# A change to a kernel

A Trainium2 kernel in Tile for eight cores. Each change is traced through the code before it is run; then its result is given, and at the end why.

## The inputs

From the reference program:

~~~python
kernel_name = 'mk_seq_preln_d1_jaxref_r8_29f8b2'
~~~

The reference program's inputs, by name, type and shape, before any split over the cores:

~~~text
L0_attn_x: bfloat16 [32, 256, 128]
L0_attn_in_proj_w: bfloat16 [512, 128]
L0_attn_conv_w: bfloat16 [256, 256, 4]
L0_attn_conv_b: bfloat16 [256]
L0_attn_dt_w: bfloat16 [256, 256]
L0_attn_dt_b: bfloat16 [256]
L0_attn_A_log: bfloat16 [256, 16]
L0_attn_D: bfloat16 [256]
L0_attn_B_w: bfloat16 [16, 256]
L0_attn_C_w: bfloat16 [16, 256]
L0_attn_out_w: bfloat16 [128, 256]
L0_ffn_sg_w: bfloat16 [256, 128]
L0_ffn_su_w: bfloat16 [256, 128]
L0_ffn_sd_w: bfloat16 [128, 256]
L0_ffn_router_w: bfloat16 [8, 128]
L0_ffn_routing_bias: bfloat16 [8]
L0_ffn_wg: bfloat16 [8, 256, 128]
L0_ffn_wu: bfloat16 [8, 256, 128]
L0_ffn_wd: bfloat16 [8, 128, 256]
~~~

## The kernel

This version passes the check below.

~~~python
import contextlib
import concourse.bass as bass
from concourse import mybir
from concourse.masks import make_identity
F32 = mybir.dt.float32
FR = mybir.dt.float32r
BF = mybir.dt.bfloat16
F16 = mybir.dt.float16
ALU = mybir.AluOpType
ACT = mybir.ActivationFunctionType
ENG = mybir.EngineType
PSUM = bass.MemoryType.PSUM
DRAM = bass.MemoryType.DRAM
GB = (1, 1, 1, 1)
B0 = (0, 1, 2, 3)
NG = len(GB)
S = 256
NS = 16
LOOK = 14
def input_shard_spec():
    return {"L0_attn_x": (("core_a", "core_b", "hbm"), None, None)}
def kernel(tc, ins, outs):
    nc = tc.nc
    out = outs[0]
    g_ = lambda n: ins["L0_attn_" + n]
    f_ = lambda n: ins["L0_ffn_" + n]
    x = g_("x")
    st = contextlib.ExitStack()
    with st:
        cp = st.enter_context(tc.tile_pool(name="const", bufs=1))
        wp = st.enter_context(tc.tile_pool(name="work", bufs=3))
        dp = st.enter_context(tc.tile_pool(name="dram", bufs=1, space=DRAM))
        psy = st.enter_context(tc.tile_pool(name="psy", bufs=1, space=PSUM))
        psb = st.enter_context(tc.tile_pool(name="psb", bufs=3, space=PSUM))
        psa = st.enter_context(tc.tile_pool(name="psa", bufs=1, space=PSUM))
        psm = st.enter_context(tc.tile_pool(name="psm", bufs=3, space=PSUM))
        def ps(name="pm", dt=F32, n=512):
            return psm.tile([128, n], dt, name=name, tag="pm")
        xs = [cp.tile([128, GB[g], 2, 128], BF, name=f"xs{g}") for g in range(NG)]
        def load_x(g):
            nc.sync.dma_start(out=xs[g][:].rearrange("k b p d -> k b (p d)"),
                              in_=x[B0[g]:B0[g] + GB[g]].rearrange("b (k p) d -> k b (p d)", p=2))
        cwb = wp.tile([128, 2, 2, 1024], BF, name="cwb", tag="wb", bufs=1)
        cw = cwb[:, 0]
        win = cp.tile([128, 4, 128], BF, name="win")
        dtw = cp.tile([128, 2, 256], BF, name="dtw")
        bcw = cp.tile([16, 2, 256], BF, name="bcw")
        alog = cp.tile([128, 2, NS], BF, name="alog")
        vec = cp.tile([128, 3, 2], BF, name="vec")
        outw = cp.tile([128, 256], BF, name="outw")
        rwn = cp.tile([8, 128], BF, name="rwn")
        rb = cp.tile([128, 8], BF, name="rb")
        wgT = cp.tile([128, 9, 256], BF, name="wgT")
        wuT = cp.tile([128, 9, 256], BF, name="wuT")
        wdT = cp.tile([128, 2, 9 * 128], BF, name="wdT")
        cwsrc = g_("conv_w")[:, :, :].rearrange("(o p) i k -> p o (i k)", p=128)
        nc.scalar.dma_start(out=cwb[:, 0, 0], in_=cwsrc[:, 0])
        nc.sync.dma_start(out=cwb[:, 0, 1], in_=cwsrc[:, 1])
        nc.scalar.dma_start(out=win[:], in_=g_("in_proj_w")[:, :].rearrange("(o p) d -> p o d", p=128))
        load_x(0)
        nc.scalar.dma_start(out=dtw[:], in_=g_("dt_w")[:, :].rearrange("(o p) i -> p o i", p=128))
        nc.sync.dma_start(out=bcw[:, 0], in_=g_("B_w")[:, :])
        nc.sync.dma_start(out=bcw[:, 1], in_=g_("C_w")[:, :])
        with nc.allow_non_contiguous_dma(reason="small"):
            for i, n in enumerate(("conv_b", "dt_b", "D")):
                nc.gpsimd.dma_start(out=vec[:, i, :], in_=g_(n)[:].rearrange("(o p) -> p o", p=128))
        nc.sync.dma_start(out=alog[:], in_=g_("A_log")[:, :].rearrange("(o p) n -> p o n", p=128))
        def ffn_loads():
            for g in range(1, NG):
                load_x(g)
            nc.sync.dma_start(out=outw[:], in_=g_("out_w")[:, :])
            nc.sync.dma_start(out=rwn[:], in_=f_("router_w")[:, :])
            nc.sync.dma_start(out=rb[:], in_=f_("routing_bias")[:].unsqueeze(0).to_broadcast([128, 8]))
            nc.sync.dma_start_transpose(out=wgT[:, 8], in_=f_("sg_w")[:, :])
            nc.sync.dma_start_transpose(out=wuT[:, 8], in_=f_("su_w")[:, :])
            nc.sync.dma_start_transpose(out=wdT[:, :, 1024:1152], in_=f_("sd_w")[:, :])
            for w_, dst in (("wg", wgT), ("wu", wuT)):
                nc.sync.dma_start_transpose(out=dst[:, 0:8].rearrange("p e i -> p (e i)"), in_=f_(w_)[:, :, :].flatten_outer_dims())
            nc.sync.dma_start_transpose(out=wdT[:, :, 0:1024], in_=f_("wd")[:, :, :].flatten_outer_dims())
        def late_loads():
            yield
            yield
            yield from clear_scratch(1)
            yield from clear_scratch(0)
        idf = cp.tile([128, 128], F32, name="idf")
        make_identity(nc, idf[:])
        idb = cp.tile([128, 128], BF, name="idb")
        idh = cp.tile([128, 128], F16, name="idh")
        idr = cp.tile([128, 128], FR, name="idr")
        nc.vector.tensor_copy(idb[:], idf[:])
        nc.vector.tensor_copy(idr[:], idf[:])
        nc.vector.tensor_copy(idh[:], idf[:])
        ones1 = cp.tile([128, 512], BF, name="ones1")
        nc.vector.memset(ones1[:], 1.0)
        eps1 = cp.tile([128, 128], BF, name="eps1")
        nc.vector.memset(eps1[:], 1e-6 / 128)
        nhalf = cp.tile([128, 4], F32, name="nhalf")
        nc.gpsimd.memset(nhalf[:], -0.5)
        xT = [cp.tile([128, GB[g], S + 4], FR, name=f"xT{g}") for g in range(NG)]
        for g in range(NG):
            nc.gpsimd.memset(xT[g][:].bitcast(F32), 0.0)
        vecf = cp.tile([128, 3, 2], F32, name="vecf")
        nc.vector.tensor_copy(vecf[:], vec[:])
        dtb2 = cp.tile([128, 2], F32, name="dtb2")
        nc.vector.tensor_scalar(out=dtb2[:], in0=vecf[:, 1], scalar1=0.5, scalar2=None, op0=ALU.mult)
        A = cp.tile([128, 2, NS], F32, name="A")
        nc.scalar.activation(A[:], alog[:], ACT.Exp)
        nc.vector.tensor_scalar(out=A[:], in0=A[:], scalar1=-0.5, scalar2=None, op0=ALU.mult)
        diagD = cp.tile([128, 2, 128], FR, name="diagD")
        cwT = cwb[:, 1].rearrange("p a (k o) -> p a k o", k=4)
        Wc = cp.tile([128, 4, 256], FR, name="Wc")
        dtwT = cp.tile([128, 2, 256], FR, name="dtwT")
        wzT = cp.tile([128, 256], FR, name="wzT")
        bT = cp.tile([128, 2, 16], FR, name="bT")
        cT = cp.tile([128, 2, 128], FR, name="cT")
        nc.gpsimd.memset(cT[:].bitcast(F32), 0.0)
        def prep_mamba():
            cwv = cw.rearrange("p o (i k) -> p o i k", k=4)
            for it in range(2):
                pt = ps("pt", BF, 1024)
                for o in range(2):
                    for k in range(4):
                        c = (k * 2 + o) * 128
                        nc.tensor.transpose(pt[:, c:c + 128], cwv[:, o, it * 128:(it + 1) * 128, k], idb[:])
                d = cwT[:, it].rearrange("p k o -> p (k o)")
                nc.scalar.copy(out=d[:, 0:512], in_=pt[:, 0:512])
                nc.vector.tensor_copy(d[:, 512:1024], pt[:, 512:1024])
            for kk in range(2):
                pc = ps()
                for k2 in range(2):
                    k = kk * 2 + k2
                    for it in range(2):
                        nc.tensor.matmul(pc[:, k2 * 256:(k2 + 1) * 256], lhsT=win[:, it, :], rhs=cwT[:, it, k, :],
                                         start=(it == 0), stop=(it == 1))
                d = Wc[:, kk * 2:kk * 2 + 2].rearrange("p k o -> p (k o)")
                if kk == 0:
                    nc.scalar.copy(out=d, in_=pc[:])
                else:
                    nc.vector.tensor_copy(d, pc[:])
        def prep_mamba2():
            pt = ps("pt", BF, 1024)
            for it in range(2):
                for o in range(2):
                    c = (it * 2 + o) * 128
                    nc.tensor.transpose(pt[:, c:c + 128], dtw[:, o, it * 128:(it + 1) * 128], idb[:])
            for it in range(2):
                for s in range(2):
                    c = 512 + (it * 2 + s) * 16
                    nc.tensor.transpose(pt[:, c:c + 16], bcw[:, s, it * 128:(it + 1) * 128], idb[0:16, 0:16])
            nc.vector.tensor_copy(dtwT[:].rearrange("p a b -> p (a b)"), pt[:, 0:512])
            bcv = pt[:, 512:576].rearrange("p (a s n) -> p a s n", a=2, s=2)
            nc.scalar.copy(out=bT[:], in_=bcv[:, :, 0, :])
            nc.scalar.copy(out=cT[:, :, 0:16], in_=bcv[:, :, 1, :])
        def prep_z():
            pt = ps("pt", BF, 1024)
            for o in range(2):
                nc.tensor.transpose(pt[:, o * 128:128 + o * 128], win[:, 2 + o, :], idb[:])
            nc.scalar.copy(out=wzT[:], in_=pt[:, 0:256])
            for o in range(2):
                nc.vector.tensor_scalar(out=diagD[:, o, :], in0=idf[:], scalar1=vecf[:, 2, o:o + 1], scalar2=None, op0=ALU.mult)
        outwT = cp.tile([128, 2, 128], FR, name="outwT")
        rwT = cp.tile([128, 8], F32, name="rwT")
        def prep_ffn():
            pt = ps("pt", BF, 1024)
            for it in range(2):
                nc.tensor.transpose(pt[:, it * 128:it * 128 + 128], outw[:, it * 128:it * 128 + 128], idb[:])
            nc.tensor.transpose(pt[:, 256:264], rwn[:], idb[0:8, 0:8])
            yield
            nc.scalar.mul(out=outwT[:].rearrange("p a b -> p (a b)"), in_=pt[:, 0:256], mul=0.5)
            nc.scalar.copy(out=rwT[:], in_=pt[:, 256:264])
            yield
        TT = [GB[g] * S for g in range(NG)]
        u = [cp.tile([128, 2, TT[g]], FR, name=f"u{g}") for g in range(NG)]
        dt = [cp.tile([128, 2, TT[g]], F32, name=f"dt{g}") for g in range(NG)]
        sz = [cp.tile([128, 2, TT[g]], F32, name=f"sz{g}") for g in range(NG)]
        dtuT = [cp.tile([128, 2 * GB[g], 256], FR, name=f"dtuT{g}") for g in range(NG)]
        BT = [cp.tile([128, 8, 2, 2], FR, name=f"BT{g}") for g in range(NG)]
        drow = [dp.tile([16, TT[g]], F16, name=f"drow{g}") for g in range(NG)]
        dw = [dp.tile([8, TT[g]], F16, name=f"dw{g}") for g in range(NG)]
        zt = cp.tile([128, 512], F32, name="zt")
        nc.gpsimd.memset(zt[:], 0.0)
        dsc = [dp.tile([128, 32 * 128], F32, name=f"dsc{i}") for i in range(2)]
        def clear_scratch(i):
            for c in range(4):
                nc.sync.dma_start(out=dsc[i][:, 1024 * c:1024 * c + 1024].rearrange("p (c f) -> p c f", c=2),
                                  in_=zt[:].unsqueeze(1).to_broadcast([128, 2, 512]))
                yield
        def scatter_b(g):
            v = dsc[g % 2][:]
            with nc.allow_non_contiguous_dma(reason="diagonal"):
                nc.sync.dma_start(out=bass.AP(v.tensor, v.offset, [[32 * 128 + 1, 128], [128, 32]]),
                                  in_=BT[g][:].rearrange("p q j n -> p (q j n)").bitcast(F32))
        mine = [cp.tile([128, GB[g], 2, 128], BF, name=f"mine{g}") for g in range(NG)]
        Cb = [None] * NG
        ev_all = []
        CQ = 2
        def ln_stats(g, src, name):
            nt = 2 * GB[g]
            stt = wp.tile([128, nt, 6], F32, name=f"st{name}", tag="st")
            mv = wp.tile([128, nt, 2], F32, name=f"mv{name}", tag="mv")
            for i in range(nt):
                nc.vector.bn_stats(out=stt[:, i, :], in_=src(i))
            for i in range(nt):
                nc.vector.bn_aggr(out=mv[:, i, :], in_=stt[:, i, :])
            rs = wp.tile([128, nt], F32, name=f"rs{name}", tag="rs")
            nc.vector.tensor_scalar(out=rs[:], in0=mv[:, :, 1], scalar1=1e-5, scalar2=None, op0=ALU.add)
            nc.gpsimd.tensor_tensor(out=rs[:], in0=rs[:], in1=nhalf[:, 0:nt], op=ALU.pow)
            return mv, rs
        def ln_apply(g, src, dst, st_, eng):
            mv, rs = st_
            for i in range(2 * GB[g]):
                eng.tensor_scalar(out=dst[:, i, :], in0=src(i), scalar1=mv[:, i, 0:1], scalar2=rs[:, i:i + 1],
                                        op0=ALU.subtract, op1=ALU.mult)
        def front_x(g):
            nb, nt = GB[g], 2 * GB[g]
            src = lambda i: xs[g][:, i // 2, i % 2, :]
            st_ = ln_stats(g, src, f"a{g}")
            yield
            xl = wp.tile([128, nt, 128], FR, name=f"xl{g}", tag="xl", bufs=1)
            ln_apply(g, src, xl, st_, nc.gpsimd if g else nc.vector)
            yield
            pt = ps()
            for i in range(nt):
                nc.tensor.matmul(pt[:, i * 128:(i + 1) * 128], lhsT=xl[:, i, :], rhs=idr[:], start=True, stop=True)
            yield
            ptv = pt[:, 0:nt * 128].rearrange("d (b p k) -> d b k p", b=nb, p=2)
            nc.scalar.copy(out=xT[g][:, :, 4:S + 4].rearrange("d b (k p) -> d b k p", p=2), in_=ptv)
        def load_c(g):
            q = len(Cb[g])
            if q < NS // CQ:
                t = wp.tile([128, CQ, TT[g]], F16, name=f"Cb{g}_{q}", tag="Cb", bufs=8)
                nc.sync.dma_start(out=t[:], in_=drow[g][CQ * q:CQ * q + CQ, :].unsqueeze(0).to_broadcast([128, CQ, TT[g]]))
                Cb[g].append(t)
        def front(g):
            nb, nt, T = GB[g], 2 * GB[g], TT[g]
            pus = []
            for o in range(2):
                pu = ps()
                for k in range(4):
                    nc.tensor.matmul(pu[:, 0:T], lhsT=Wc[:, k, o * 128:(o + 1) * 128],
                                     rhs=xT[g][:, :, 1 + k:1 + k + S], start=(k == 0), stop=(k == 3))
                pus.append(pu)
            yield
            for o in range(2):
                nc.scalar.activation(u[g][:, o, :], pus[o][:, 0:T], ACT.Identity, bias=vecf[:, 0, o:o + 1])
            pds = []
            for o in range(2):
                pd = ps()
                for it in range(2):
                    nc.tensor.matmul(pd[:, 0:T], lhsT=dtwT[:, it, o * 128:(o + 1) * 128], rhs=u[g][:, it, :], start=(it == 0), stop=(it == 1))
                pds.append(pd)
            pb = ps()
            for i in range(nt):
                for it in range(2):
                    nc.tensor.matmul(pb[:, i * 16:(i + 1) * 16], lhsT=u[g][:, it, i * 128:(i + 1) * 128], rhs=bT[:, it, :],
                                     start=(it == 0), stop=(it == 1))
            yield
            dth = wp.tile([128, 2, T], F32, name=f"dth{g}", tag="t4", bufs=2)
            for o in range(2):
                nc.scalar.activation(dth[:, o, :], pds[o][:, 0:T], ACT.Tanh, scale=0.5, bias=dtb2[:, o:o + 1])
            nc.scalar.mul(out=BT[g][:].rearrange("p q j n -> p j q n"), in_=pb[:, 0:nt * 16].rearrange("p (j q n) -> p j q n", j=2, n=2), mul=0.5)
            pc = ps()
            for it in range(2):
                nc.tensor.matmul(pc[:, 0:T], lhsT=cT[:, it, :], rhs=u[g][:, it, :], start=(it == 0), stop=(it == 1))
            yield
            nc.vector.tensor_scalar(out=dt[g][:], in0=dth[:], scalar1=1.0, scalar2=2e-4, op0=ALU.add, op1=ALU.max)
            crow = wp.tile([16, T], F16, name=f"crow{g}", tag="th", bufs=3)
            nc.scalar.copy(out=crow[:], in_=pc[0:16, 0:T])
            Cb[g] = []
            if g:
                scatter_b(g)
            else:
                nc.sync.dma_start(out=drow[g][:], in_=crow[:])
                for q in range(8):
                    load_c(g)
            dtu = wp.tile([128, 2, T], FR, name=f"dtu{g}", tag="t4", bufs=2)
            nc.vector.tensor_tensor(out=dtu[:], in0=dt[g][:], in1=u[g][:].bitcast(F32), op=ALU.mult)
            for o in range(2):
                nc.vector.memset(dt[g][:, o].rearrange("p (b t) -> p b t", t=S)[:, :, 0:1], 1e30)
            pts = []
            for h in range(nb):
                pt = ps()
                for i2 in range(2):
                    for o in range(2):
                        c = (i2 * 2 + o) * 128
                        nc.tensor.matmul(pt[:, c:c + 128], lhsT=dtu[:, o, (2 * h + i2) * 128:(2 * h + i2 + 1) * 128], rhs=idr[:],
                                         start=True, stop=True)
                pts.append(pt)
            yield
            for h in range(nb):
                nc.scalar.copy(out=dtuT[g][:, 2 * h:2 * h + 2, :].rearrange("p a d -> p (a d)"), in_=pts[h][:])
            if g:
                nc.sync.dma_start(out=drow[g][:], in_=crow[:])
                yield
        def zpath(g):
            T = TT[g]
            pzs = []
            for o in range(2):
                pz = ps()
                nc.tensor.matmul(pz[:, 0:T], lhsT=wzT[:, o * 128:(o + 1) * 128], rhs=xT[g][:, :, 4:S + 4], start=True, stop=True)
                pzs.append(pz)
            yield
            th = wp.tile([128, 2, T], F32, name="thz", tag="t4", bufs=2)
            for o in range(2):
                nc.scalar.activation(th[:, o], pzs[o][:, 0:T], ACT.Tanh, scale=0.5)
            yield
            for o in range(2):
                nc.vector.scalar_tensor_tensor(out=sz[g][:, o, :], in0=th[:, o], scalar=1.0, in1=pzs[o][:, 0:T], op0=ALU.add, op1=ALU.mult)
            yield
        def units(g):
            return [(g, q, o, b) for q in range(NS // 2) for o in range(2) for b in range(GB[g])]
        allu = [q for g in range(NG) for q in units(g)]
        atile = {}
        def exp_unit(i):
            g, q, o, b = allu[i]
            nb = GB[g]
            if b == 0 and (nb == 2 or o == 0):
                t = wp.tile([128, 2, 2, S], F32, name="a", tag="a", bufs=LOOK // 2 + 1)
                if nb == 2:
                    for j in range(2):
                        nc.scalar.activation(t[:, :, j, :], dt[g][:, o, :].rearrange("p (b t) -> p b t", b=nb), ACT.Exp,
                                             scale=A[:, o, 2 * q + j:2 * q + j + 1])
                    for b2 in range(2):
                        atile[(g, q, o, b2)] = t[:, b2]
                else:
                    for o2 in range(2):
                        for j in range(2):
                            nc.scalar.activation(t[:, o2, j, :], dt[g][:, o2, :], ACT.Exp, scale=A[:, o2, 2 * q + j:2 * q + j + 1])
                        atile[(g, q, o2, 0)] = t[:, o2]
        diag = {}
        Yt = {}
        def diag_unit(g, q):
            t = wp.tile([128, 2, 2, 128], FR, name="diag", tag="diag", bufs=5)
            if g == 0:
                nc.gpsimd.affine_select(out=t[:], in_=BT[g][:, q].bitcast(F32).unsqueeze(3).to_broadcast([128, 2, 2, 128]),
                                        pattern=[[0, 2], [0, 2], [-1, 128]],
                                        compare_op=ALU.is_equal, fill=0.0, base=0, channel_multiplier=1)
            else:
                nc.sync.dma_start(out=t[:].rearrange("p a b t -> p (a b t)").bitcast(F32), in_=dsc[g % 2][:, 512 * q:512 * q + 512])
            diag[(g, q)] = t
        def start_y(g):
            for b in range(GB[g]):
                t = psy.tile([128, 512], F32, name=f"Y{g}_{b}", tag="Y")
                Yt[(g, b)] = t
                for o in range(2):
                    nc.tensor.matmul(t[:, o * S:(o + 1) * S], lhsT=diagD[:, o, :], rhs=u[g][:, o, b * S:(b + 1) * S], start=(o == 0), stop=False,
                                     skip_group_check=True)
        pbt, hct = {}, {}
        DV = lambda i: (i % 3 == 2 if i < 16 else i % 11 == 10) or i >= len(allu) - 2
        def prod_b(i):
            g, q, o, b = allu[i]
            if (g, q) not in diag:
                diag_unit(g, q)
            dg = diag[(g, q)]
            pb = psb.tile([128, 2, 2, 128], F32, name="pb", tag="pb")
            pbt[i] = pb
            nc.tensor.matmul(pb[:], lhsT=eps1[:], rhs=ones1[:], start=True, stop=False, skip_group_check=True)
            for j in range(2):
                nc.tensor.matmul(pb[:, :, j, :], lhsT=dtuT[g][:, 2 * b + j, o * 128:(o + 1) * 128], rhs=dg[:, 2 * b + j, :, :],
                                 start=False, stop=(j == 1), skip_group_check=True)
        def scan_unit(i):
            g, q, o, b = allu[i]
            while len(Cb[g]) < min(NS // CQ, q + 4):
                load_c(g)
            dv = DV(i)
            h = wp.tile([128, 2, S], F16 if dv else F32, name="h", tag="h")
            nc.vector.tensor_tensor_scan(out=h[:].rearrange("p a t -> p (a t)"), data0=atile[(g, q, o, b)].rearrange("p a t -> p (a t)"),
                                         data1=pbt.pop(i)[:].rearrange("p a j t -> p (a j t)"), initial=0.0, op0=ALU.mult, op1=ALU.add)
            hC = wp.tile([128, 2, S], F16 if dv else FR, name="hC", tag="hC", bufs=4)
            eng = nc.vector if dv else nc.gpsimd
            eng.tensor_tensor(out=hC[:], in0=h[:], in1=Cb[g][q][:, :, b * S:(b + 1) * S], op=ALU.mult)
            hct[i] = hC
        def add_y(i):
            g, q, o, b = allu[i]
            hC = hct.pop(i)
            for j in range(2):
                nc.tensor.matmul(Yt[(g, b)][:, o * S:(o + 1) * S], lhsT=idh[:] if DV(i) else idr[:], rhs=hC[:, j, :],
                                 start=False, stop=(q == NS // 2 - 1 and j == 1), skip_group_check=True)
        def top2(g, pp):
            nt = 2 * GB[g]
            nc.vector.tensor_scalar(out=pp[:], in0=pp[:], scalar1=0.5, scalar2=0.5, op0=ALU.mult, op1=ALU.add)
            m8 = wp.tile([128, nt, 8], F32, name=f"m8{g}", tag="m8")
            for i in range(nt):
                nc.vector.max(out=m8[:, i, :], in_=pp[:, i, :])
            ssum = wp.tile([128, nt], F32, name=f"ssum{g}", tag="ssum")
            nc.vector.tensor_tensor(out=ssum[:], in0=m8[:, :, 0], in1=m8[:, :, 1], op=ALU.add)
            nc.vector.memset(m8[:, :, 2:8], -1.0)
            rep = wp.tile([128, nt, 8], F32, name=f"rep{g}", tag="rep")
            for i in range(nt):
                nc.vector.match_replace(out=rep[:, i, :], in_to_replace=m8[:, i, :], in_values=pp[:, i, :], imm_value=0.0)
            rsum = wp.tile([128, nt], F32, name=f"rsum{g}", tag="rsum")
            nc.vector.reciprocal(rsum[:], ssum[:])
            nc.vector.tensor_tensor(out=pp[:], in0=pp[:], in1=rep[:], op=ALU.subtract)
            wv = wp.tile([128, nt, 8], F16, name=f"wv{g}", tag="wv")
            nc.vector.tensor_tensor(out=wv[:], in0=pp[:], in1=rsum[:].unsqueeze(2).to_broadcast([128, nt, 8]), op=ALU.mult)
            return wv
        def finish(g, acc, x1):
            nc.vector.tensor_tensor(out=mine[g][:].rearrange("k b p d -> k (b p) d"), in0=acc[:], in1=x1[:], op=ALU.add)
            nb, tail = GB[g], g == NG - 1
            if not ev_all:
                ev_all.append(cp.tile([128, 8 * 4 * 256], BF, name="every"))
            every = ev_all[0][:, 2048 * B0[g]:2048 * (B0[g] + nb)].rearrange("k (r b f) -> k r b f", r=8, b=nb)
            mv_ = mine[g][:].rearrange("k b p d -> k (b p d)")
            ev = every.rearrange("k r b f -> k r (b f)")
            with tc.collective(replica_groups=[list(range(8))], shared_outs=[ev], sems=1) as cc:
                (recv,) = cc.sems
                inc = cc.remote_dma_broadcast_einops(ev, mv_, remote_sem=recv, repeat="R p f -> S p R f")
                cc.wait_inc(recv, inc, acquire=[ev])
            ov = out[:, :, :].rearrange("(r b) (k p) d -> k r b (p d)", b=4, p=2)
            for b in range(nb):
                if tail:
                    for hf in range(2):
                        (nc.sync if hf else nc.scalar).dma_start(out=ov[:, 4 * hf:4 * hf + 4, B0[g] + b, :], in_=every[:, 4 * hf:4 * hf + 4, b, :])
                else:
                    nc.sync.dma_start(out=ov[:, :, B0[g] + b, :], in_=every[:, :, b, :])
        def post_tail(g):
            T, nt = S, 2
            yz = wp.tile([128, 2, 2, 128], FR, name=f"yz{g}", tag="t4", bufs=2)
            for o in range(2):
                nc.vector.tensor_tensor(out=yz[:, o].rearrange("q p k -> q k p"),
                                        in0=Yt[(g, 0)][:, o * S:(o + 1) * S].rearrange("q (k p) -> q k p", p=2),
                                        in1=sz[g][:, o, :].rearrange("q (k p) -> q k p", p=2), op=ALU.mult)
            px = ps()
            for i in range(nt):
                for o in range(2):
                    nc.tensor.matmul(px[:, i * 128:(i + 1) * 128], lhsT=yz[:, o, i, :], rhs=outwT[:, o, :], start=(o == 0), stop=(o == 1))
            yield
            x1 = wp.tile([128, nt, 128], F32, name=f"x1_{g}", tag="x1", bufs=2)
            nc.vector.tensor_tensor(out=x1[:].rearrange("k i d -> k (i d)"), in0=px[:, 0:nt * 128],
                                    in1=xs[g][:].rearrange("k b p d -> k (b p d)"), op=ALU.add)
            st_ = ln_stats(g, lambda i: x1[:, i, :], f"b{g}")
            yield
            xt = wp.tile([128, nt, 128], F32, name=f"xt{g}", tag="th", bufs=3)
            ln_apply(g, lambda i: x1[:, i, :], xt, st_, nc.vector if g == NG - 1 else nc.gpsimd)
            if g < NG - 1:
                yield
            pt = ps()
            for i in range(nt):
                nc.tensor.transpose(pt[:, i * 128:(i + 1) * 128], xt[:, i, :], idf[:])
            yield
            xtF = wp.tile([128, T], F32, name=f"xtF{g}", tag="th", bufs=3)
            nc.vector.tensor_copy(xtF[:], pt[:, 0:T])
            xtT = wp.tile([128, T], F16, name=f"xtT{g}", tag="xtT", bufs=2)
            nc.scalar.copy(out=xtT[:], in_=pt[:, 0:T])
            pr = ps()
            for i in range(nt):
                nc.tensor.matmul(pr[:, i * 8:(i + 1) * 8], lhsT=xtF[:, i * 128:(i + 1) * 128], rhs=rwT[:], start=True, stop=True)
            lg = wp.tile([128, nt, 8], F32, name=f"lg{g}", tag="lg")
            nc.vector.tensor_tensor(out=lg[:], in0=pr[:, 0:nt * 8].rearrange("p (a b) -> p a b", b=8), in1=rb[:].unsqueeze(1).to_broadcast([128, nt, 8]), op=ALU.add)
            order = [8] + list(range(8))
            sgb = [wp.tile([128, 4, 512], F16, name=f"sgb{c}", tag="a", bufs=LOOK // 2 + 1) for c in range(3)]
            sgt = [sgb[q // 4][:, q % 4] for q in range(9)]
            def gate(q):
                pg = ps()
                for it in range(2):
                    nc.tensor.matmul(pg[:, it * T:(it + 1) * T], lhsT=wgT[:, order[q], it * 128:(it + 1) * 128], rhs=xtT[:], start=True, stop=True)
                nc.scalar.activation(sgt[q], pg[:], ACT.Silu)
            acc = psa.tile([128, nt, 128], F32, name=f"acc{g}", tag="acc")
            hht = {}
            xws = []
            def up(q, rhs, direct):
                pu = psb.tile([128, 512], F32, name="puy", tag="pb")
                for it in range(2):
                    nc.tensor.matmul(pu[:, it * T:(it + 1) * T], lhsT=wuT[:, order[q], it * 128:(it + 1) * 128], rhs=rhs, start=True, stop=True)
                hh = wp.tile([128, 512], F16, name="hh", tag="hh", bufs=3)
                hht[q] = hh
                if direct:
                    nc.vector.tensor_tensor(out=hh[:], in0=sgt[q], in1=pu[:], op=ALU.mult)
                else:
                    us = wp.tile([128, 512], F16, name="us", tag="us")
                    nc.scalar.copy(out=us[:], in_=pu[:])
                    nc.vector.tensor_tensor(out=hh[:], in0=sgt[q], in1=us[:], op=ALU.mult)
            def upx(q):
                up(q, xws[(q - 1) // 2][:, (q - 1) % 2], q % 2 == 1)
            def down(q):
                hh = hht.pop(q)
                for it in range(2):
                    for i in range(nt):
                        nc.tensor.matmul(acc[:, i, :], lhsT=hh[:, it * T + i * 128:it * T + (i + 1) * 128],
                                         rhs=wdT[:, it, order[q] * 128:(order[q] + 1) * 128],
                                         start=(q == 0 and it == 0 and i == 0), stop=(q == 8 and it == 1), skip_group_check=True)
            def scale2(c):
                pw = (psm if c % 2 else psy).tile([128, 2, T], F32, name="pwb", tag="pm" if c % 2 else "Y")
                for j in range(2):
                    for i in range(nt):
                        nc.tensor.matmul(pw[:, j, i * 128:(i + 1) * 128], lhsT=wv[:, i, 2 * c + j:2 * c + j + 1].to_broadcast([128, 128]),
                                         rhs=idh[:], start=True, stop=True)
                xw = wp.tile([128, 2, T], F16, name=f"xw{g}", tag="xwt", bufs=4)
                xb = xtT[:].unsqueeze(1).to_broadcast([128, 2, T])
                if c < 2:
                    nc.vector.tensor_tensor(out=xw[:], in0=xb, in1=pw[:], op=ALU.mult)
                else:
                    pws = wp.tile([128, 2, T], F16, name="pws", tag="us")
                    nc.scalar.copy(out=pws[:], in_=pw[:])
                    nc.vector.tensor_tensor(out=xw[:], in0=xb, in1=pws[:], op=ALU.mult)
                xws.append(xw)
            gate(0)
            gate(1)
            pp = wp.tile([128, nt, 8], F32, name=f"pp{g}", tag="pp")
            nc.scalar.activation(pp[:], lg[:], ACT.Tanh, scale=0.5)
            up(0, xtT[:], True)
            gate(2)
            gate(3)
            wv = top2(g, pp)
            down(0)
            gate(4)
            scale2(0)
            scale2(1)
            gate(5)
            upx(1)
            upx(2)
            gate(6)
            scale2(2)
            upx(3)
            down(1)
            upx(4)
            down(2)
            gate(7)
            scale2(3)
            upx(5)
            down(3)
            gate(8)
            upx(6)
            down(4)
            upx(7)
            down(5)
            upx(8)
            down(6)
            down(7)
            down(8)
            finish(g, acc, x1)
            yield
        def post(g):
            nb, nt, T = GB[g], 2 * GB[g], TT[g]
            tail = g == NG - 1
            yz = wp.tile([128, 2, nb, 2, 128], FR, name=f"yz{g}", tag="t4", bufs=2)
            for b in range(nb):
                for o in range(2):
                    nc.vector.tensor_tensor(out=yz[:, o, b].rearrange("q p k -> q k p"),
                                            in0=Yt[(g, b)][:, o * S:(o + 1) * S].rearrange("q (k p) -> q k p", p=2),
                                            in1=sz[g][:, o, b * S:(b + 1) * S].rearrange("q (k p) -> q k p", p=2), op=ALU.mult)
            px = ps()
            for i in range(nt):
                for o in range(2):
                    nc.tensor.matmul(px[:, i * 128:(i + 1) * 128], lhsT=yz[:, o, i // 2, i % 2, :], rhs=outwT[:, o, :],
                                     start=(o == 0), stop=(o == 1))
            yield
            x1 = wp.tile([128, nt, 128], F32, name=f"x1_{g}", tag="x1", bufs=2)
            nc.vector.tensor_tensor(out=x1[:].rearrange("k i d -> k (i d)"), in0=px[:, 0:nt * 128],
                                    in1=xs[g][:].rearrange("k b p d -> k (b p d)"), op=ALU.add)
            st_ = ln_stats(g, lambda i: x1[:, i, :], f"b{g}")
            yield
            xt = wp.tile([128, nt, 128], F32, name=f"xt{g}", tag="th", bufs=3)
            ln_apply(g, lambda i: x1[:, i, :], xt, st_, nc.vector if g == NG - 1 else nc.gpsimd)
            if g < NG - 1:
                yield
            pt = ps()
            for i in range(nt):
                nc.tensor.transpose(pt[:, i * 128:(i + 1) * 128], xt[:, i, :], idf[:])
            yield
            xtF = wp.tile([128, T], F32, name=f"xtF{g}", tag="th", bufs=3)
            nc.vector.tensor_copy(xtF[:], pt[:, 0:T])
            xtT = wp.tile([128, T], F16, name=f"xtT{g}", tag="xtT", bufs=2)
            nc.scalar.copy(out=xtT[:], in_=pt[:, 0:T])
            pr = ps()
            for i in range(nt):
                nc.tensor.matmul(pr[:, i * 8:(i + 1) * 8], lhsT=xtF[:, i * 128:(i + 1) * 128], rhs=rwT[:], start=True, stop=True)
            yield
            lg = wp.tile([128, nt, 8], F32, name=f"lg{g}", tag="lg")
            nc.vector.tensor_tensor(out=lg[:], in0=pr[:, 0:nt * 8].rearrange("p (a b) -> p a b", b=8), in1=rb[:].unsqueeze(1).to_broadcast([128, nt, 8]), op=ALU.add)
            yield
            pp = wp.tile([128, nt, 8], F32, name=f"pp{g}", tag="pp")
            nc.scalar.activation(pp[:], lg[:], ACT.Tanh, scale=0.5)
            yield
            wv = top2(g, pp)
            if not tail:
                pw = ps("pw", F16, 1024)
                for i in range(nt):
                    nc.tensor.transpose(pw[0:8, i * 128:(i + 1) * 128], wv[:, i, :], idh[:])
                yield
            xw = {}
            if not tail:
                wrow = wp.tile([8, T], F16, name=f"wrow{g}", tag="wrow", bufs=1)
                nc.scalar.copy(out=wrow[:], in_=pw[0:8, 0:T])
                nc.sync.dma_start(out=dw[g][:], in_=wrow[:])
                wb = wp.tile([128, 8, T], F16, name=f"wb{g}", tag="wb", bufs=1)
                for q in range(2):
                    nc.sync.dma_start(out=wb[:, 4 * q:4 * q + 4, :], in_=dw[g][4 * q:4 * q + 4, :].unsqueeze(0).to_broadcast([128, 4, T]))
            def scale(e):
                t = wp.tile([128, T], F16, name=f"xw{g}", tag="xw", bufs=4)
                if tail:
                    pw = psb.tile([128, 512], F32, name="pwb", tag="pb")
                    for i in range(nt):
                        nc.tensor.matmul(pw[:, i * 128:(i + 1) * 128], lhsT=wv[:, i, e:e + 1].to_broadcast([128, 128]), rhs=idh[:], start=True, stop=True)
                    nc.vector.tensor_tensor(out=t[:], in0=xtT[:], in1=pw[:, 0:T], op=ALU.mult)
                else:
                    nc.gpsimd.tensor_tensor(out=t[:], in0=xtT[:], in1=wb[:, e, :], op=ALU.mult)
                xw[e] = t
            if not tail:
                for _ in range(2):
                    yield
            acc = psa.tile([128, nt, 128], F32, name=f"acc{g}", tag="acc")
            order = [8] + list(range(8))
            fu = [(e, (0, 1)) for e in order] if nb == 1 else [(e, (it,)) for e in order for it in range(2)]
            pgu, hht, sgu = {}, {}, {}
            def up(q):
                e, its = fu[q]
                pg = ps()
                pu = psy.tile([128, 512], F32, name="puy", tag="Y") if tail else ps()
                rhs_u = xtT[:] if e == 8 else xw[e][:]
                for c, it in enumerate(its):
                    nc.tensor.matmul(pg[:, c * T:(c + 1) * T], lhsT=wgT[:, e, it * 128:(it + 1) * 128], rhs=xtT[:], start=True, stop=True)
                for c, it in enumerate(its):
                    nc.tensor.matmul(pu[:, c * T:(c + 1) * T], lhsT=wuT[:, e, it * 128:(it + 1) * 128], rhs=rhs_u, start=True, stop=True)
                pgu[q] = (pg, pu)
            def gate(q):
                pg, pu = pgu.pop(q)
                sg = wp.tile([128, 512], F16, name="sg", tag="sg")
                nc.scalar.activation(sg[:], pg[:], ACT.Silu)
                if tail and q % 2 == 0:
                    sgu[q] = (sg, pu)
                else:
                    us = wp.tile([128, 512], F16, name="us", tag="us")
                    nc.scalar.copy(out=us[:], in_=pu[:])
                    sgu[q] = (sg, us)
            def mul(q):
                hh = wp.tile([128, 512], F16, name="hh", tag="hh", bufs=3)
                a_, b_ = sgu.pop(q)
                nc.vector.tensor_tensor(out=hh[:], in0=a_[:], in1=b_[:], op=ALU.mult)
                hht[q] = hh
            def down(q):
                e, its = fu[q]
                hh = hht.pop(q)
                for c, it in enumerate(its):
                    for i in range(nt):
                        nc.tensor.matmul(acc[:, i, :], lhsT=hh[:, c * T + i * 128:c * T + (i + 1) * 128], rhs=wdT[:, it, e * 128:(e + 1) * 128],
                                         start=(q == 0 and c == 0 and i == 0), stop=(q == len(fu) - 1 and it == 1), skip_group_check=True)
            scale(0)
            yield
            scale(1)
            up(0)
            yield "burst"
            for q in range(len(fu) + 2):
                if q < len(fu):
                    gate(q)
                if 1 <= q <= len(fu):
                    mul(q - 1)
                if q + 3 < len(fu) and fu[q + 3][0] not in xw:
                    scale(fu[q + 3][0])
                if q + 1 < len(fu):
                    up(q + 1)
                if q >= 2:
                    down(q - 2)
                yield "end" if q == len(fu) - 1 else None
            finish(g, acc, x1)
            yield
        def drain(gen):
            for _ in gen:
                pass
        st.enter_context(tc.manual_schedule(engines={ENG.Activation, ENG.SP}))
        if True:
            ffn_loads()
            prep_mamba()
            drain(front_x(0))
            prep_mamba2()
            drain(front(0))
            prep_z()
            ll = late_loads()
            next(ll)
        with tc.manual_schedule(engines={ENG.PE, ENG.DVE, ENG.Pool}):
            lim = [len(units(0))]
            nxt = [0]
            bursting = set()
            def fronts():
                yield from zpath(0)
                for g in range(1, NG):
                    yield from front_x(g)
                    yield from front(g)
                    yield ("front", g)
                    yield from zpath(g)
            def prep():
                for _ in range(4):
                    yield
                yield from prep_ffn()
            streams = [[fronts(), None], [prep(), None]]
            def step_streams():
                for s_ in list(streams):
                    try:
                        r = next(s_[0])
                    except StopIteration:
                        streams.remove(s_)
                        continue
                    if isinstance(r, tuple):
                        lim[0] += len(units(r[1]))
                    elif r == "burst":
                        bursting.add(s_[1])
                    elif r == "end":
                        bursting.discard(s_[1])
            def pump(upto):
                while nxt[0] < min(upto, lim[0]):
                    exp_unit(nxt[0])
                    nxt[0] += 1
            def ensure(k):
                while lim[0] <= k:
                    step_streams()
                pump(k + 1)
            NU = len(allu)
            fresh = None
            i = 0
            pump(4)
            for k in range(3):
                prod_b(k)
            start_y(0)
            for g in range(NG):
                for k in range(len(units(g))):
                    ensure(i)
                    scan_unit(i)
                    if i + 3 < NU:
                        ensure(i + 3)
                        prod_b(i + 3)
                    if i + 4 < NU and lim[0] > i + 4:
                        g2, q2 = allu[i + 4][:2]
                        while len(Cb[g2]) < min(NS // CQ, q2 + 2):
                            load_c(g2)
                    if i + 8 < NU and lim[0] > i + 8 and allu[i + 8][:2] not in diag:
                        diag_unit(*allu[i + 8][:2])
                    if g > 0 and k == 0:
                        add_y(i - 1)
                    elif g > 0 and k == 1:
                        p = post(g - 1)
                        next(p)
                        fresh = [p, g - 1]
                    elif g > 0 and k == 2:
                        start_y(g)
                        add_y(i - 2)
                        add_y(i - 1)
                    elif i >= 1:
                        add_y(i - 1)
                    i += 1
                    next(ll, None)
                    step_streams()
                    if g == NG - 1 and bursting:
                        step_streams()
                    if fresh:
                        streams.insert(0, fresh)
                        fresh = None
                    if not bursting:
                        pump(min(i + min(LOOK, 5 + i // 3), nxt[0] + 2))
            add_y(i - 1)
            streams.insert(0, [post_tail(NG - 1), NG - 1])
            while streams:
                step_streams()
~~~

## The check

Each version is built for the chip and then run in the instruction-level simulator with its race detector on. The run must end, and the outputs must be finite and agree with the reference within bounds. A version can fail by a data race, a semaphore race, a deadlock, NaN or inf, wrong values, a read of memory that it has not written, or a refusal by the build. The simulator fills memory that was never written with NaN and refuses most reads of bytes that still belong to an earlier tile. Tile gives a tile its slot at its first write; tiles of one tag take their slots in the order in which the code first writes them, while other ready work may be reordered; a deadlock over slots is found when the kernel is built.

## Change 1, to the kernel above

~~~diff
--- before.py
+++ after.py
@@ -192,6 +192,7 @@
                                   in_=BT[g][:].rearrange("p q j n -> p (q j n)").bitcast(F32))
         mine = [cp.tile([128, GB[g], 2, 128], BF, name=f"mine{g}") for g in range(NG)]
         Cb = [None] * NG
+        streams = []
         ev_all = []
         CQ = 2
         def ln_stats(g, src, name):
@@ -363,7 +364,7 @@
             while len(Cb[g]) < min(NS // CQ, q + 4):
                 load_c(g)
             dv = DV(i)
-            h = wp.tile([128, 2, S], F16 if dv else F32, name="h", tag="h")
+            h = wp.tile([128, 2, S], F16 if dv else F32, name="h", tag="h", bufs=4)
             nc.vector.tensor_tensor_scan(out=h[:].rearrange("p a t -> p (a t)"), data0=atile[(g, q, o, b)].rearrange("p a t -> p (a t)"),
                                          data1=pbt.pop(i)[:].rearrange("p a j t -> p (a j t)"), initial=0.0, op0=ALU.mult, op1=ALU.add)
             hC = wp.tile([128, 2, S], F16 if dv else FR, name="hC", tag="hC", bufs=4)
@@ -501,7 +502,10 @@
             up(0, xtT[:], True)
             gate(2)
             gate(3)
+            yield
             wv = top2(g, pp)
+            while len(streams) > 1:
+                yield
             down(0)
             gate(4)
             scale2(0)
@@ -682,7 +686,7 @@
                 for _ in range(4):
                     yield
                 yield from prep_ffn()
-            streams = [[fronts(), None], [prep(), None]]
+            streams.extend([[fronts(), None], [prep(), None]])
             def step_streams():
                 for s_ in list(streams):
                     try:
~~~

### Trace

1. Hunks in order.
   - Hunk 1 adds `streams = []` in the kernel's scope.
   - Hunk 2 gives the work tag "h" `bufs=4`, where the pool default was 3.
   - Hunk 3 adds, in `post_tail`, a `yield` after `gate(3)`, then `while len(streams) > 1: yield` between `top2` and `down(0)`. The tiles alive across the first `yield` are pp, sgb, xtT, `hht[0]`, x1 and the unwritten acc.
   - Hunk 4 turns the assignment of `streams` into `streams.extend(...)`.

2. Name binding. Does any line still rebind `streams`, leaving `post_tail` with another list? The remaining uses are `list(streams)`, `streams.remove(s_)`, `streams.insert(0, ...)` and `while streams:`, all on the same object. The `with` block opens no Python scope. `streams` is filled once by `extend`, so the initial contents equal the old ones.

3. Tag "h". Only `scan_unit` asks for it, so no second request can disagree on the count. The largest tile is 2·256·4 = 2048 bytes per partition, so growth is 2048 bytes. The scan writes h and the product to hC reads it; later units now reuse four slots, where they reused three before. Tile orders that reuse, and more slots loosen it.

4. Space, in bytes per partition. Const pool:
   - xs 2048; win, dtw, bcw 3072; alog, vec, outw, rwn, rb 896; wgT, wuT, wdT 13824.
   - identities 1536; ones1, eps1, nhalf 1312; xT 4224; vecf, dtb2, A 192.
   - diagD, Wc, dtwT, wzT 8192; bT, cT, outwT, rwT 2208; u, dt, sz, dtuT 32768; BT, zt, mine 4608; every 16384.
   - Sum 91264.

   Work pool: wb 8192, Cb 8192, t4 4096, th 3072, a 8·4096 = 32768, diag 10240, h 8192, hC 8192, xl 1024, x1 2048, xtT 1024, hh, us and sg 9216, xwt 4096, xw 2048, wrow 512, small tags 1440. Sum 104352. The total is 195616. The Trainium skill's SBUF page gives about 208 KiB usable, 212992, so over 17000 bytes remain.

5. Does the wait loop end? At the insertion of `post_tail`, `fronts()` needs 3 + 3·12 = 39 yields and prep 4 + 2, and the loop has stepped at least 64 times, so both are gone. Only `post(2)` may remain. It never tests `streams`, so it runs to StopIteration and is removed. No other entry contains the new loop.

6. How far is `post(2)` then? Its yields are: px 1, stats 2, apply 3, transpose 4, pr 5, lg 6, pp 7, pw 8, two more 10, scale(0) 11, burst 12, q = 0..10 at 13..23, finish 24.
   - `post(1)` stands at 15 when g=2 ends, still bursting. In g=3 it takes 16,17 at k=0, then 18,19 at k=1, and 20,21 ("end") at k=2.
   - `post(2)` takes yield 1 at k=1 and, through that double step, 2 and 3 at k=2. From k=3 it takes 4, 5, and so on, reaching 12 at k=11 with 13 in the same trip. Then come 15, 17, 19, and 21 at k=15.

7. Closing rounds: the tail's px with post(2)'s q=9 (22); the tail's stats with q=10, including `down(8)` (23); the tail's transposes with `finish(2)` (24). In round 4 the tail emits through `gate(3)` and yields; `post(2)` emits nothing and is removed. In round 5 `top2` runs, `len(streams)` is 1, and the loop body is never entered. Thus the new yields insert no instruction between the tail's own.

8. Could the single acc slot (`psa`, `bufs=1`) be caught in a cycle? `finish(2)` reads the old acc in round 3, while the tail's first write, `down(0)`, is in round 5. The held `hht[0]` uses one of three hh slots, but `post(2)` requests no hh after round 3, so nothing waits on it. The pm, pb and Y banks see the same request order as before.

9. Data across the yield: pp is written by the Tanh before `up(0)`, and `top2` reads the same local afterwards. wv is bound before `scale2(0)`. No operand, engine or access pattern is new, and collective order is unchanged: `finish(2)` precedes `finish(3)`.

10. Weighing. The pauses reduce to the same emission order and the fourth h slot fits. The riskiest point is the tail's `down(0)` on acc, closed by `finish(2)` having been emitted in round 3 and guarded by `while len(streams) > 1`. A pass is forecast.

Verdict before the run: it passes the check (chance of passing: 95 in 100).

### Result

The version passed the check.

## Why change 1 passed

A near version deadlocked:

~~~text
concourse.bass_interp.DeadlockException: Deadlock detected!
Tile acc3_2229 (needed by I-2268, InstMatmult from kernel.py::479) is waiting for a slot of tag 'acc' of pool 'psa' (bufs=1); all of that tag's slots are held by acc2_2005.
If the tiles on a line above must be live at the same time, raise bufs= for their tag or give some of them another tag.
Core 0, ins I-2269, InstMatmult from kernel.py::479 deadlocked waiting for instruction I-2268, InstMatmult from kernel.py::479 to start in instruction I-2269
Core 0, ins I-2270, InstMatmult from kernel.py::479 deadlocked waiting for instruction I-2269, InstMatmult from kernel.py::479 to start in instruction I-2270
[cut]
~~~

From that version to this one:

~~~diff
--- before.py
+++ after.py
@@ -193,4 +193,5 @@
         mine = [cp.tile([128, GB[g], 2, 128], BF, name=f"mine{g}") for g in range(NG)]
         Cb = [None] * NG
+        streams = []
         ev_all = []
         CQ = 2
@@ -502,5 +503,8 @@
             gate(2)
             gate(3)
+            yield
             wv = top2(g, pp)
+            while len(streams) > 1:
+                yield
             down(0)
             gate(4)
@@ -598,5 +602,5 @@
                 xw[e] = t
             if not tail:
-                for _ in range(3):
+                for _ in range(2):
                     yield
             acc = psa.tile([128, nt, 128], F32, name=f"acc{g}", tag="acc")
@@ -683,5 +687,5 @@
                     yield
                 yield from prep_ffn()
-            streams = [[fronts(), None], [prep(), None]]
+            streams.extend([[fronts(), None], [prep(), None]])
             def step_streams():
                 for s_ in list(streams):
~~~

The easiest place to break is the single acc slot: `acc = psa.tile(...)` comes from a pool with `bufs=1`, and both `post(2)` and `post_tail(3)` take it. The tail is inserted at the head of `streams`, so it is stepped first in each round. Its first write, in `down(0)`, must be emitted after `finish(2)` has emitted its read of acc2, because PE, which writes acc, and DVE, which reads it in `finish`, are both under `manual_schedule` and keep code order.

With `for _ in range(2)`, `post(2)` ends the main loop at its 21st yield and emits `finish(2)` in closing round 3. The tail stops in round 4 at the new `yield` and writes acc3 in round 5, when `len(streams)` is 1.

The near version has `range(3)` and neither pause. There `post(2)` ends the main loop at yield 20, and its `finish(2)` would come in round 5. The tail's `down(0)` is emitted in round 4, ahead of even acc2's last matmuls. The message names no rounds, but it fits this count: acc3 waits for tag 'acc', all slots held by acc2, and the next matmuls queue behind it. The slot rule comes from the code and the message. `while len(streams) > 1` would likely hold the tail back with `range(3)` too (not run); here its body is never entered.

The trace in hindsight. The forecast was right. Steps 6 to 8 decided it: the yields of `post(2)` were counted to 24, `finish(2)` placed in closing round 3, and the tail's acc write in round 5. The near version's deadlock confirms that this round count was the real risk. The recount agrees: 91264 + 104352 = 195616 bytes, leaving about 17,200 of about 208 KiB, and 39 yields for `fronts()`. No step rested on left-out lines. The result settles the acc slot, the fourth "h" slot and the shared `streams` list for the build and the simulator; it is no run on the chip.

To carry over. When yields are added to or removed from interleaved generators that share a one-slot tag under a manual schedule, count the rounds to see that the old tile's last read is emitted before the new tile's first write.
